# A change to a kernel

A Trainium2 kernel in raw Bass. Each change is traced through the code before it is run; then its result is given, and at the end why.

## The inputs

From the reference program:

~~~python
kernel_name = 'mk_seq_preln_d1_jaxref_r8_ea6a46'
_drawn_inputs = setup_inputs
def setup_inputs(seed: int=0):
    np.random.seed(seed)
    _w = jnp.asarray
    def _L0_attn_setup():
        import jax, jax.numpy as jnp
        import numpy as np
        NQ, NKV, HD, SW = (32, 8, 64, 64)
        QM = NQ // NKV
        def _rope_tables(L):
            inv_freq = (1.0 / 1024.0) ** jnp.linspace(0.0, 1.0, HD // 4)
            inv_freq = jnp.concatenate([inv_freq, jnp.zeros(HD // 4)])
            theta = jnp.arange(L, dtype=jnp.float32)[:, None] * inv_freq[None, :]
            return (jnp.cos(theta), jnp.sin(theta))
        def _apply_rope(x, cos, sin):
            x1, x2 = jnp.split(x, 2, axis=-1)
            return jnp.concatenate([x1 * cos + x2 * sin, -x1 * sin + x2 * cos], axis=-1)
        key = jax.random.key(seed)
        k1, k2, k3 = jax.random.split(key, 3)
        B, L, D = (1, 256, 256)
        x = jax.random.normal(k1, (B, L, D), jnp.float32)
        W_qkv = jax.random.normal(k2, (D, (NQ + 2 * NKV) * HD), jnp.float32) * 0.02
        W_out = jax.random.normal(k3, (NQ * HD, D), jnp.float32) * 0.02
        s = jnp.zeros((1, NKV, QM), jnp.float32)
        return {'x': x, 'W_qkv': W_qkv, 'W_out': W_out, 's': s}
    _L0_attn_in = _L0_attn_setup()
    def _L0_ffn_setup():
        import math
        import jax, jax.numpy as jnp
        import numpy as np
        NUM_EXPERTS = 8
        TOP_K = 2
        CAP_FACTOR = 1.25
        D_MODEL = 256
        D_HIDDEN = 1024
        B, S = (4, 256)
        key = jax.random.key(seed)
        ks = jax.random.split(key, 6)
        x = jax.random.normal(ks[0], (B, S, D_MODEL), dtype=jnp.float32)
        gating_w = jax.random.normal(ks[1], (D_MODEL, NUM_EXPERTS), dtype=jnp.float32) * (1.0 / math.sqrt(D_MODEL))
        w1 = jax.random.normal(ks[2], (NUM_EXPERTS, D_MODEL, D_HIDDEN), dtype=jnp.float32) * (1.0 / math.sqrt(D_MODEL))
        b1 = jnp.zeros((NUM_EXPERTS, D_HIDDEN), dtype=jnp.float32)
        w2 = jax.random.normal(ks[3], (NUM_EXPERTS, D_HIDDEN, D_MODEL), dtype=jnp.float32) * (1.0 / math.sqrt(D_HIDDEN))
        b2 = jnp.zeros((NUM_EXPERTS, D_MODEL), dtype=jnp.float32)
        return {'x': x, 'gating_w': gating_w, 'w1': w1, 'b1': b1, 'w2': w2, 'b2': b2}
    _L0_ffn_in = _L0_ffn_setup()
    _d = {'L0_attn_x': _L0_attn_in['x'], 'L0_attn_W_qkv': _L0_attn_in['W_qkv'], 'L0_attn_W_out': _L0_attn_in['W_out'], 'L0_attn_s': _L0_attn_in['s'], 'L0_ffn_gating_w': _L0_ffn_in['gating_w'], 'L0_ffn_w1': _L0_ffn_in['w1'], 'L0_ffn_b1': _L0_ffn_in['b1'], 'L0_ffn_w2': _L0_ffn_in['w2'], 'L0_ffn_b2': _L0_ffn_in['b2']}
    _x0 = _d['L0_attn_x']
    _d['L0_attn_x'] = jax.random.normal(jax.random.fold_in(jax.random.key(seed), 1), (4, 512, 256), dtype=_x0.dtype)
    del _x0
    return _d
def setup_inputs(seed=0):
    import zlib
    import numpy as np
    out = dict(_drawn_inputs(seed))
    spreads = {'L0_attn_s': (0.0, 0.1), 'L0_ffn_b1': (0.0, 0.1), 'L0_ffn_b2': (0.0, 0.1)}
    factors = {}
    for name, (base, spread) in spreads.items():
        noise = np.random.default_rng([zlib.crc32(name.encode()), seed]).standard_normal(out[name].shape)
        drawn = base * np.exp(spread * noise) if base else spread * noise
        out[name] = jnp.asarray(drawn.astype(out[name].dtype))
    for name, factor in factors.items():
        out[name] = (out[name] * factor).astype(out[name].dtype)
    return out
~~~

## The kernel

This version passes the check below. Parts that the changes do not touch are left out, as marked.

~~~python
from contextlib import ExitStack
import concourse.bass as bass
from concourse import mybir
from concourse.alu_op_type import AluOpType as ALU
F32 = mybir.dt.float32
F32R = mybir.dt.float32r
U32 = mybir.dt.uint32
ACT = mybir.ActivationFunctionType
AX = mybir.AxisListType.X
P = 128
B, L, D = 4, 512, 256
T = B * L
TILES = T // P
TPB = L // P
KC = D // P
NKV, QM, HD = 8, 4, 64
NQ = NKV * QM
GROUPS = B * NKV
BAND = 64
GW = QM * HD + 2 * HD
RH = HD // 4
PAIRS = QM // 2
UNITS = QM * TPB
E, HID, CAP, TOPK = 8, 1024, 640, 2
HC = HID // P
SLOTT = CAP // P
HALF = CAP // 2
EPS = 1e-5
# ... lines 29 to 33 left out
BLK = 32
QUADS = P // BLK
BLOCKS = L // BLK
KV, Q01, Q23 = 0, 1, 2
CHUNKS = 3
def moe_layer(nc, x, w_qkv, w_out, sink, gate_w, w1, b1, w2, b2, rope, out):
    ctx = ExitStack()
    with ctx:
# ... lines 42 to 44 left out
        def sem(name):
            return ctx.enter_context(nc.semaphore(name))
        def sb(name, shape, dt=F32, c=ctx):
            return c.enter_context(nc.sbuf_tensor(name, shape, dt))
        banks = [ctx.enter_context(nc.psum_tensor(f"bank{i}", [P, 512], F32)) for i in range(8)]
        FFN2 = banks[3:8]
        PV, SCORE, PROJ = banks[0:4], banks[4:7], banks[7]
# ... lines 52 to 56 left out
        LN_TILES = TILES - TPB
        x_sb = sb("x_sb", [P, TILES, D])
        identity = sb("identity", [P, P])
# ... lines 60 to 65 stand in the diff
        rstd = sb("rstd", [P, LN_TILES])
        rstd_late = sb("rstd_late", [P, LN_TILES])
        bias_late = sb("bias_late", [P, LN_TILES])
# ... lines 69 to 75 left out
        gate_cols = sb("gate_cols", [P, E])
# ... lines 77 to 95 left out
        s_const = sem("s_const")
        s_x_in = [None] + [sem(f"s_x_in{b}") for b in range(1, B)]
        s_w_in = [sem(f"s_w_in{i}") for i in range(2)]
        s_w_hi = sem("s_w_hi")
        s_w_lo = sem("s_w_lo")
# ... lines 101 to 106 left out
        s_small_in = sem("s_small_in")
# ... lines 108 to 111 left out
        s_ln = sem("s_ln")
        s_sink = sem("s_sink")
        s_denom = sem("s_denom")
# ... lines 115 to 118 left out
        s_std = sem("s_std")
        s_norm = sem("s_norm")
        s_norm_turned = sem("s_norm_turned")
        s_xT_hi = sem("s_xT_hi")
# ... lines 123 to 128 stand in the diff
        s_proj = sem("s_proj")
        s_proj_part = sem("s_proj_part")
        s_chunk_out = sem("s_chunk_out")
        s_swapped = [sem(f"s_swapped{i}") for i in range(CHUNKS)]
        s_rot = sem("s_rot")
        s_k_twice = sem("s_k_twice")
        s_v_turned = sem("s_v_turned")
        s_v_next = sem("s_v_next")
# ... lines 137 to 166 left out
        s_gate_cols = sem("s_gate_cols")
# ... lines 168 to 195 left out
        w_raw = [sb(f"w_raw{i}", [P, KC, GW], c=actx) for i in range(2)]
        w_hi = [sb(f"w_hi{i}", [P, KC, GW], F32R, c=actx) for i in range(2)]
        w_lo = [sb(f"w_lo{i}", [P, KC, GW], F32R, c=actx) for i in range(2)]
        xcur = [sb(f"xcur{i}", [P, 2, KC, L], F32R, c=actx) for i in range(2)]
        chunk_sb = [sb(f"chunk_sb{i}", [P, L], c=actx) for i in range(CHUNKS)]
        swap_sb = [sb(f"swap_sb{i}", [P, L], c=actx) for i in range(CHUNKS)]
        rope_sb = sb("rope_sb", [P, 2, L], c=actx)
# ... lines 203 to 208 left out
        v_next = sb("v_next", [P, TPB, HD], c=actx)
        qk_st = [sb(f"qk_st{i}", [P, PAIRS + 1, L], c=actx) for i in range(2)]
# ... lines 211 to 217 left out
        sink_exp = sb("sink_exp", [P, UNITS], c=actx)
# ... lines 219 to 223 left out
        ones, before = recip_wide[:, 0, 0:P], heads_sb[:, 0, 0:P]
# ... lines 225 to 260 left out
        CHUNK_OUT_AT = {-15: KV, -13: Q01, -5: Q23}
        TURN_V_AT, V_NEXT_AT = -8, -7
        ROT_AT = {2: Q23, -12: KV, -11: Q01}
        SPLIT_AT, SECOND_SPLIT_AT = -15, -10
        PV_AT, at = {}, 0
# ... lines 266 to 271 stand in the diff
        Y_FIRST_OUT_AT, Y_OUT_AT, RESIDUAL_AT = 30, 31, 38
        ODD_ORDER = (1, 0)
        LAST_RESIDUAL_AT = {29: 0, 31: 1}
# ... lines 275 to 293 left out
        TURN_X_AT, X2T_AT = {36: 0, 38: 1}, {37: 0, 39: 1}
        STATS_AT, VAR_AT = {36: 1, 37: 3, 38: 0, 39: 2}, 53
        IDS_AT = 41
# ... lines 297 to 305 stand in the diff
                                     gate_cols[:, :].unsqueeze(1).broadcast_to([P, TPB, E]), ALU.mult)
        def mark_chosen(eng):
            return eng.tensor_tensor(chosen[:, :, :], onehot[:, :, 0, :],
                                     onehot[:, :, 1, :], ALU.add)
        def weights_of(eng):
            return eng.tensor_tensor(xn2[:, :, D + 1:ROW], gates[:, :, :],
                                     top_sum[:, :].unsqueeze(2).broadcast_to([P, TPB, E]), ALU.mult)
        def pick(eng):
            return eng.tensor_tensor(picked[:, :, :, :], onehot[:, :, :, :],
# ... lines 315 to 320 stand in the diff
        LATE_RSTD_AT = {2 * UNITS + 5: 0, 7 * UNITS + 5: 1}
        LATE_PERIODS = [3, 4, 5, 6, 8, 9, 13, 14, 15, 16, 17, 22]
        LATE_NORM_AT = {p * UNITS + 2: i for i, p in enumerate(LATE_PERIODS)}
# ... lines 324 to 326 left out
        def xT_part(n, part):
            b, t = divmod(n, TPB)
            return xcur[b % 2][:, part, :, t * P:(t + 1) * P]
# ... lines 330 to 337 stand in the diff
            return PV[2] if last else PROJ
        def count_bank(last):
            return PV[3] if last else PROJ
        def chunk_cols(c):
            return slice(QM * HD, GW) if c == KV else slice((c - Q01) * P, (c - Q01) * P + P)
        block = ctx.enter_context(nc.Block())
        @block.sync
        def _(sp):
            for t in range(TPB):
                sp.dma_start(x_sb[:, t, :], x_rows[:, t, :]).then_inc(s_tile_in[t], 16)
            QW, KW = NQ * HD, NKV * HD
            w_rows = w_qkv.rearrange("(c p) n -> p c n", p=P)
            def load_w(g, j):
                if later(g - 1):
                    sp.wait_ge(s_w_lo, g - 1)
                k = g % NKV
                sp.dma_start(w_raw[j][:, :, 0:QM * HD],
                             w_rows[:, :, bass.ds(k * (QM * HD), QM * HD)]).then_inc(s_w_in[j], 16)
                sp.dma_start(w_raw[j][:, :, QM * HD:QM * HD + HD],
                             w_rows[:, :, bass.ds(k * HD + QW, HD)]).then_inc(s_w_in[j], 16)
                sp.dma_start(w_raw[j][:, :, QM * HD + HD:GW],
                             w_rows[:, :, bass.ds(k * HD + (QW + KW), HD)]).then_inc(s_w_in[j], 16)
            def swap_halves(g, c):
                q = g * CHUNKS + c
                sp.wait_ge(s_chunk_out, q + 1)
                for base in (0,) if c == KV else (0, HD):
                    for to, of in ((0, HD // 2), (HD // 2, 0)):
                        sp.dma_start(swap_sb[c][base + to:base + to + RH, :],
                                     chunk_sb[c][base + of:base + of + RH, :]).then_inc(s_swapped[c], 16)
            def k_twice(g, j):
                sp.wait_ge(s_rot, g * CHUNKS + 1)
                sp.dma_start(qk_st[j][HD:P, PAIRS, :], qk_st[j][0:HD, PAIRS, :]).then_inc(s_k_twice, 16)
            def v_out(g):
                sp.wait_ge(s_v_next, g + 1)
                if g > 0:
                    sp.wait_ge(s_v_in[(g - 1) % 2], ((g - 1) // 2 + 1) * (16 * QUADS))
                sp.dma_start(v_rows, v_next[:, :, :].rearrange("p t d -> p (t d)")).then_inc(s_v_out, 16)
            def v_in(g, j):
# ... lines 376 to 378 left out
                for a in range(QUADS):
                    sp.dma_start(v_quads[j][a * BLK:(a + 1) * BLK, :, :],
                                 v_rows.rearrange("(c j) n -> j c n", j=BLK)).then_inc(s_v_in[j], 16)
# ... lines 382 to 386 left out
            def recip_spread(g):
# ... lines 388 to 390 left out
                for p in range(PAIRS):
                    sp.dma_start(recip_wide[p * HD:(p + 1) * HD, :, :].rearrange("p a (c i) -> p a c i", i=BLK),
                                 recip_rows.rearrange("(x a c) i -> x a c i", x=1, a=QUADS)[:, :, p * 8:p * 8 + 8, :]
                                 .broadcast_to([HD, QUADS, 8, BLK])).then_inc(s_recip_in, 16)
            load_w(0, 0)
            sp.dma_start(rope_sb[:, :, :], rope).then_inc(s_small_in, 16)
            sp.dma_start(sink_all[:, :], sink.rearrange("a k m -> a (k m)").partition_broadcast(P)
# ... lines 398 to 406 stand in the diff
                sp.dma_start(out_rows[:, b * TPB:(b + 1) * TPB, :],
                             x_sb[:, b * TPB:(b + 1) * TPB, :]).then_inc(s_out_init, 16)
            for g in range(GROUPS - 1):
# ... lines 410 to 449 left out
        def _(pool):
# ... lines 451 to 456 left out
            nc.gpsimd.affine_select(out=identity[:, :], in_=identity[:, :], compare_op=ALU.not_equal, fill=1.0,
                                    base=0, pattern=[[-1, P]], channel_multiplier=1).then_inc(s_const, 1)
            for buf in swap_sb:
                nc.gpsimd.memset(buf[:, :], 0.0)
            own(nc.gpsimd.memset(x2T[:, 0:KC + 1, :], 0.0))
            nc.gpsimd.memset(x2T[:, KC, 0:1].bitcast(U32), int(NOWHERE)).then_inc(s_const, 1)
            def split(g, j, half):
# ... lines 464 to 475 stand in the diff
                                   pattern=[[-BLK, 2 * TPB - 1], [-P, QUADS], [-1, BLK]], base=P * a + (TPB - 1) * BLK,
                                   channel_multiplier=1, allow_small_or_imprecise_dtypes=True))
# ... lines 478 to 488 left out
            nc.gpsimd.tensor_copy(before_r[:, :], before[:, :]).then_inc(s_const, 1)
# ... lines 490 to 492 left out
            def rotate(g, j, c):
                q = g * CHUNKS + c
                rows = slice(0, HD) if c == KV else slice(0, P)
                pool.wait_ge(s_chunk_out, q + 1)
                pool.wait_ge(s_swapped[c], g * 32 if c == KV else g * 64 if c == Q01 else (g + 1) * 64)
                if c == KV and g > 1:
                    pool.wait_ge(s_scores, (g - 1) * UNITS)
                straight, swapped = chunk_sb[c][rows, :], swap_sb[c][rows, :]
                base = before_group + (q - Q23) * ROT_STEPS
                nc.gpsimd.tensor_tensor(straight, straight, rope_sb[rows, 0, :], ALU.mult).then_inc(s_pool, 1)
                nc.gpsimd.tensor_tensor(swapped, swapped, rope_sb[rows, 1, :], ALU.mult).then_inc(s_pool, 1)
                pool.wait_ge(s_pool, base + 2)
                if q == Q23:
                    pool.wait_ge(s_rot, Q23)
                nc.gpsimd.tensor_tensor(qk_st[j][rows, PAIRS if c == KV else c - Q01, :], straight, swapped,
                                        ALU.add).then_inc(s_rot, 1)
# ... lines 509 to 572 left out
            def add_rows(e):
# ... lines 574 to 576 left out
                for s in range(SLOTT):
                    pool.wait_ge(s_weighted, e * SLOTT + s + 1)
                    nc.gpsimd.indirect_dma_start(
                        out_tokens, bass.IndirectOffsetOnAxis(ap=slots[e % 2][:, s, D:D + 1].bitcast(U32), axis=0),
                        expert_sb[:, s, :], None, bounds_check=T - 1, oob_is_err=False,
                        compute_op=ALU.add).then_inc(s_added, 16)
# ... lines 583 to 589 left out
        def _(act):
            def square_root(part):
                nc.scalar.activation(std[:, part], var_eps[:, part], ACT.Sqrt).then_inc(s_std, 1)
            def root(n, part):
                act.wait_ge(s_var, n + 1)
                square_root(part)
            def norm_hi(n):
                act.wait_ge(s_norm_turned, n + 1)
                if n // TPB > 1:
                    act.wait_ge(s_proj, (n // TPB - 1) * NKV * CHUNKS)
                nc.scalar.activation(xT_part(n, 0), norm_bank(n)[:, 0:D].rearrange("p (c q) -> p c q", c=KC),
                                     ACT.Copy).then_inc(s_xT_hi, 1)
            def chunk_out(g, c):
                q = g * CHUNKS + c
# ... lines 604 to 619 stand in the diff
                    chunk_out(g, CHUNK_OUT_AT[n])
                if n == V_NEXT_AT:
                    v_copy(g)
                if 0 <= n < UNITS:
                    act.wait_ge(s_neg_max, g * UNITS + n + 1)
                    nc.scalar.activation(probs[(g * UNITS + n) % RING][:, :], probs[(g * UNITS + n) % RING][:, :], ACT.Exp,
                                         bias=neg_max[j][:, n:n + 1], scale=-1.0,
                                         accum_out=sums[j][:, n:n + 1]).then_inc(s_probs, 1)
                if n == Y_FIRST_OUT_AT and g < GROUPS - 1:
# ... lines 629 to 631 left out
                    nc.scalar.activation(y_sb[1][:, 1, :], PV[3][:, 0:D], ACT.Copy).then_inc(s_y_first_out, 1)
                if n == Y_OUT_AT and g < GROUPS - 1:
                    act.wait_ge(s_y, 2 * g + 2 + 1)
                    nc.scalar.activation(y_sb[1][:, 0, :], PV[1][:, 0:D], ACT.Copy).then_inc(s_y_out, 1)
                    if later(g):
                        act.wait_ge(s_residual, 2 * g)
                    for second in range(2):
                        ins = nc.scalar.activation(y_sb[0][:, second, :], PV[2 * second][:, 0:D], ACT.Copy)
                    ins.then_inc(s_y_out, 1)
                if n == SINK_AT:
                    act.wait_ge(s_sink_arg, g + 1)
# ... lines 643 to 657 stand in the diff
            def load_wo(k):
                for p in range(PAIRS):
                    act.dma_start(wo_sb[p * HD:(p + 1) * HD, 2 * k:2 * k + 2, :],
                                 w_out.rearrange("(k m d) n -> d k m n", m=QM, d=HD)[:, k, 2 * p:2 * p + 2, :]
# ... lines 662 to 675 left out
            def w2_split(e, half):
                if half == 0:
                    act.wait_ge(s_w2_in, e * 16 + 16)
                    if e == 0:
                        act.wait_ge(s_rot, GROUPS * CHUNKS)
                    if e > 1:
                        act.wait_ge(s_expert, (e - 1) * SLOTT)
                rows = slice(half * (HC // 2), (half + 1) * (HC // 2))
# ... lines 684 to 686 left out
            def act_ahead(m):
                if m == W1_IN_AT:
                    act.wait_ge(s_proj, GROUPS * CHUNKS)
# ... lines 690 to 692 left out
                if m in W1_HI_AT:
                    w1_split(0, W1_HI_AT[m])
                if m in W2_HI_AT:
# ... lines 696 to 702 stand in the diff
                    zero_rows(m // UNITS)
                if m in LATE_STD_AT:
                    root(1 + LATE_STD_AT[m], LATE_PARTS[LATE_STD_AT[m]])
                if m in LATE_NORM_AT:
# ... lines 707 to 709 left out
                    nc.scalar.activation(xn1, x_sb[:, TPB + i, :], ACT.Identity,
                                         bias=bias_late[:, i:i + 1], scale=rstd_late[:, i:i + 1]).then_inc(s_norm, 1)
# ... lines 712 to 714 left out
            def norm2(b, t):
# ... lines 716 to 719 left out
                nc.scalar.activation(xn2[:, t, 0:D], x_sb[:, b * TPB + t, :], ACT.Identity,
                                     bias=norm_bias[:, t:t + 1], scale=rstd[:, t:t + 1]).then_inc(s_norm2, 1)
            def act_route(r, b, last):
# ... lines 723 to 728 stand in the diff
                    act.wait_ge(s_zero_rows, 16 * E)
                    nc.scalar.activation(x2T[:, half * 4:half * 4 + 4, :],
                                         turned_bank(half, last)[:, :].rearrange("p (c q) -> p c q", c=4),
                                         ACT.Copy).then_inc(s_x2T, 1)
                if r in NORM2_AT and not last:
# ... lines 734 to 741 left out
                if r == WEIGHTS_AT and last:
                    norm2(b, 0)
                    act.wait_ge(s_neg_top, b + 1)
                    nc.scalar.activation(gates[:, :, :], gates[:, :, :], ACT.Exp).then_inc(s_gate_exp, 1)
# ... lines 746 to 748 left out
            act.wait_ge(s_residual, 2 * GROUPS)
            act.wait_ge(s_b1_turned, 1)
            nc.scalar.activation(b1_sb[:, :, :], PV[3][:, 0:E * HC].rearrange("p (e c) -> p e c", e=E),
                                 ACT.Copy).then_inc(s_b1, 1)
# ... lines 753 to 759 left out
            def relus(e):
                for c in range(HC):
# ... lines 762 to 765 left out
                    for half in range(2):
                        ins = nc.scalar.activation(hidden[c % 2][:, half * HALF:(half + 1) * HALF],
                                                   banks[4 + 2 * (c % 2) + half][:, 0:HALF], ACT.Relu,
                                                   bias=b1_sb[:, e, c:c + 1])
# ... lines 770 to 786 left out
        def _(dve):
# ... lines 788 to 816 left out
            def dve_step(n, g, j):
# ... lines 818 to 856 left out
                if n in LAST_RESIDUAL_AT and g == GROUPS - 1:
# ... lines 858 to 861 left out
                    nc.vector.tensor_tensor(x_sb[:, t:t + 2, :], x_sb[:, t:t + 2, :],
                                            PV[half][:, :].rearrange("p (t d) -> p t d", t=2),
                                            ALU.add).then_inc(s_residual, 1)
                    if half == 1:
                        dve.wait_ge(s_norm2, (B - 1) * TPB)
                        for a in range(TPB):
                            if a % 2 == 0:
# ... lines 869 to 874 stand in the diff
                normalise(n, n)
            for n in range(TPB):
# ... lines 877 to 897 stand in the diff
            def dve_route(r, b, last):
                def step(ins):
                    route_steps[0] += 1
                    ins.then_inc(s_route, 1)
                    dve.wait_ge(s_route, route_steps[0])
                if r in STATS_AT and not last:
# ... lines 904 to 906 left out
                    dve.wait_ge(s_residual, b * (2 * NKV) + (2 * NKV - t % 2))
# ... lines 908 to 913 left out
                if r == CENTRE_AT:
                    dve.wait_ge(s_logits, b + 1)
                    dve.wait_ge(s_mean_part, b + 1)
                    nc.vector.tensor_tensor(logits[:, :, :], logits_bank(last)[:, 0:TPB * E].rearrange("p (t e) -> p t e", e=E),
                                            mean_part[:, :, :], ALU.subtract).then_inc(s_centred, 1)
# ... lines 919 to 960 left out
                if r == PICK_AT:
                    dve.wait_ge(s_place, b + 1)
                    pick(nc.vector).then_inc(s_picked, 1)
                    if not last:
                        nc.vector.tensor_tensor(slot_base[:, :], slot_base[:, :], batch_total[:, :],
                                                ALU.add).then_inc(s_slot_base, 1)
                if r == INDICES_AT:
# ... lines 968 to 972 left out
                    nc.vector.scalar_tensor_tensor(scatter_idx[:, :].rearrange("p (t c) -> p t c", c=TOPK),
                                                   full[:, :, :], NOWHERE, slot_f[:, :, :],
                                                   ALU.mult, ALU.add).then_inc(s_routed, 1)
                if r == WEIGHTS_AT:
                    dve.wait_ge(s_gate_exp, b * TPB + (1 if last else TPB))
                    if last:
                        step(nc.vector.tensor_reduce(gate_sum[:, :], gates[:, :, :], AX, ALU.add))
                        step(nc.vector.tensor_tensor(mean_part[:, :, :], gates[:, :, :], chosen[:, :, :].bitcast(F32), ALU.mult))
                        step(nc.vector.tensor_reduce(top_sum[:, :], mean_part[:, :, :], AX, ALU.add))
                    step(nc.vector.scalar_tensor_tensor(top_sum[:, :], gate_sum[:, :], 1e-8, top_sum[:, :], ALU.mult, ALU.add))
                    nc.vector.reciprocal(top_sum[:, :], top_sum[:, :]).then_inc(s_top_inv, 1)
                    if later(b):
# ... lines 985 to 1004 stand in the diff
                    i = LATE_STATS_AT[m]
                    dve.wait_ge(s_x_in[1 + i // TPB], 16)
                    ln(nc.vector.bn_stats(stats[:, i, :], x_sb[:, TPB + i, :]))
                    ln(nc.vector.bn_aggr(mean_var[:, i, :], stats[:, i, :]))
                if m in LATE_VAR_AT:
                    var_of(LATE_PARTS[LATE_VAR_AT[m]])
                if m in LATE_RSTD_AT:
                    i = LATE_RSTD_AT[m]
                    part = LATE_PARTS[i]
# ... lines 1014 to 1016 left out
                    nc.vector.tensor_copy(rstd_late[:, part], rstd[:, part]).then_inc(s_late, 1)
            all_periods(dve, dve_step, dve_route, dve_ahead)
            def slots_split(e):
                for c in range(3):
                    n0, n1 = c * 512, min(KC * CAP, c * 512 + 512)
                    dve.wait_ge(s_slots_hi, e * 3 + (c + 1))
                    nc.vector.tensor_tensor(slots_lo[:, n0:n1], banks[c][:, 0:n1 - n0],
                                            slots_hi[:, n0:n1].bitcast(F32), ALU.subtract).then_inc(s_slots_lo, 1)
            def hidden_split(e):
                if later(e):
                    dve.wait_ge(s_expert, e * SLOTT)
                for c in range(HC):
# ... lines 1029 to 1032 left out
                    nc.vector.tensor_tensor(hidden_lo[:, c, :], hidden[c % 2][:, :],
                                            hidden_hi[:, c, :].bitcast(F32), ALU.subtract).then_inc(s_hidden_lo, 1)
            def rows_out(e):
                if later(e):
                    dve.wait_ge(s_added, e * SLOTT * 16)
                for s in range(SLOTT):
                    dve.wait_ge(s_expert, e * SLOTT + (s + 1))
                    nc.vector.tensor_tensor(expert_sb[:, s, :], FFN2[s][:, 0:D],
                                            b2_sb[:, e, :], ALU.add).then_inc(s_expert_sb, 1)
# ... lines 1042 to 1049 left out
        def _(pe):
            start_ahead(pe, "pe")
            pe.wait_ge(s_const, 2)
            def turn_norm(n):
                pe.wait_ge(s_norm, n + 1)
                for kc in range(KC):
                    ins = nc.tensor.transpose(norm_bank(n)[:, kc * P:(kc + 1) * P],
                                              xn2[:, n, kc * P:(kc + 1) * P] if n < TPB else xn1[:, kc * P:(kc + 1) * P],
                                              identity[:, :])
                ins.then_inc(s_norm_turned, 1)
            def pe_ahead(m):
                if m in LATE_TURN_AT:
                    pe.wait_ge(s_chunk_out, (m // UNITS + 1) * CHUNKS + Q01 + 1)
# ... lines 1063 to 1076 stand in the diff
                if second:
                    pe.wait_ge(s_proj_part, g * 2)
                else:
                    pe.wait_ge(s_w_lo, g + 1)
                    pe.wait_ge(s_xT_lo, (g // NKV + 1) * TPB)
                    pe.wait_ge(s_chunk_out, g * CHUNKS)
                    if g > 2:
                        pe.wait_ge(s_y_first_out, g - 2)
                for kc in range(KC):
                    for m, (part, w) in enumerate([(0, w_hi[j]), (1, w_hi[j]), (0, w_lo[j])]):
                        for p in range(2):
                            c, rows = (KV, Q01)[(p + second) % 2], slice(p * HD, (p + 1) * HD)
                            ins = nc.tensor.matmul(chunk_bank(c)[:, :], w[rows, kc, chunk_cols(c)],
                                                   xcur[g // NKV % 2][rows, part, kc, :],
                                                   start=(second == 0 and kc == 0 and m == 0),
                                                   stop=(second == 1 and kc == KC - 1 and m == 2))
# ... lines 1093 to 1099 stand in the diff
                    pe.wait_ge(s_centred, g // NKV)
                if g % NKV == 5 and g > NKV:
                    pe.wait_ge(s_place, g // NKV)
# ... lines 1103 to 1115 stand in the diff
                    U = g * UNITS + n
                    if n == 0:
                        pe.wait_ge(s_rot, g * CHUNKS + Q01 + 1)
                        pe.wait_ge(s_k_twice, g * 16 + 16)
                    if n == UNITS // 2:
                        pe.wait_ge(s_rot, g * CHUNKS + Q23 + 1)
                    if later(U - 1):
                        pe.wait_ge(s_neg_max, U - 1)
                    for hh in range(2):
                        half = slice(hh * HD, (hh + 1) * HD)
                        nc.tensor.matmul(SCORE[SCORE_OF[n // 2][hh]][:, :], qk_st[j][half, h // 2, t * P:(t + 1) * P],
                                         qk_st[j][half, PAIRS, :], start=True, stop=True).then_inc(s_scores, 1)
# ... lines 1128 to 1134 stand in the diff
                        if later(2 * g):
                            pe.wait_ge(s_y_out, 2 * g)
                        if g + 2 < GROUPS:
                            pe.wait_ge(s_chunk_out, (g + 2) * CHUNKS + KV + 1)
                    for blk in PV_AT[n]:
                        c, d = divmod(blk, TPB)
                        for a in range(QUADS):
                            rows = slice(a * BLK, (a + 1) * BLK)
                            for p in range(PAIRS):
                                ins = nc.tensor.matmul(PV[a][p * HD:(p + 1) * HD, 0:2 * P],
                                                       v_quads[j][rows, d, c * HD:(c + 1) * HD],
                                                       probs_t[j][rows, blk, p * 2 * P:(p + 1) * 2 * P],
# ... lines 1147 to 1152 stand in the diff
                    project(g, j, PROJ_AT[n])
                if n in Y_AT:
                    half = Y_AT[n]
                    pe.wait_ge(s_heads, 2 * g + (half if g == GROUPS - 1 else 1) + 1 + 1)
                    if g < NKV and half == 0:
                        pe.wait_ge(s_wo_in[g % 2], (g // 2 + 1) * (16 * PAIRS))
# ... lines 1159 to 1165 left out
                    else:
                        if half == 1:
                            pe.wait_ge(s_y_part, 2 * g + 2)
                        for second in (half, 1 - half):
                            for h in range(2):
                                for p in range(PAIRS):
                                    a, rows = 2 * second + (p + half) % 2, slice(p * HD, (p + 1) * HD)
                                    ins = nc.tensor.matmul(
                                        PV[a][:, 0:D], heads_sb[rows, a, h * P:(h + 1) * P],
                                        wo_sb[rows, (g % NKV) * 2 + h, :],
                                        start=(half == 0 and h == 0), stop=(half == 1 and h == 1))
                                    if h == 1 and half == 0 and second == 1:
                                        ins.then_inc(s_y_part, 1)
                                    if h == 1 and half == 1:
# ... lines 1180 to 1197 stand in the diff
                    if last:
                        pe.wait_ge(s_heads, 2 * GROUPS + 1)
                    else:
                        pe.wait_ge(s_chunk_out, (b * NKV + NKV + 3) * CHUNKS + Q01 + 1)
                    if half == 1 and not last:
                        pe.wait_ge(s_x2T, 2 * b + 1)
                    pe.wait_ge(s_residual, b * (2 * NKV) + (2 * NKV - 1 + half if last else 2 * NKV))
# ... lines 1205 to 1210 left out
                if r == LOGITS_AT:
                    if last:
                        pe.wait_ge(s_heads, 2 * GROUPS + 1)
                    else:
                        pe.wait_ge(s_chunk_out, (b * NKV + NKV + 4) * CHUNKS + Q01 + 1)
# ... lines 1216 to 1222 left out
                if r == COUNT_AT:
                    pe.wait_ge(s_chosen, b + 1)
                    if last:
                        pe.wait_ge(s_heads, 2 * GROUPS + 1)
                    else:
                        pe.wait_ge(s_chunk_out, (b * NKV + NKV + 5) * CHUNKS + Q01 + 1)
# ... lines 1229 to 1235 left out
                    if not last:
                        ins = nc.tensor.matmul(count_bank(last)[:, TPB * E:2 * TPB * E].rearrange("p (t e) -> p t e", e=E),
                                               ones_r[:, :], chosen[:, :, :], start=True, stop=True)
                    ins.then_inc(s_prefix, 1)
            all_periods(pe, pe_step, pe_route, pe_ahead)
            pe.wait_ge(s_bias_in, 32)
# ... lines 1242 to 1248 stand in the diff
                    pe.wait_ge(s_slots_lo, e * 3)
                    pe.wait_ge(s_hidden, e * HC)
                for m in range(KC * SLOTT):
                    kc, s = divmod(m, SLOTT)
# ... lines 1253 to 1323 left out
~~~

## The check

Each version is built for the chip and then run in the instruction-level simulator with its race detector on. The run must end, and the outputs must be finite and agree with the reference within bounds. A version can fail by a data race, a semaphore race, a deadlock, NaN or inf, wrong values, a read of memory that it has not written, or a refusal by the build. The simulator fills memory that was never written with NaN and refuses most reads of bytes that still belong to an earlier tile.

## Change 1, to the kernel above

~~~diff
--- before.py
+++ after.py
@@ -60,6 +60,7 @@
         stats = sb("stats", [P, LN_TILES, 6])
         mean_var = sb("mean_var", [P, LN_TILES, 2])
         var_eps = sb("var_eps", [P, LN_TILES])
+        eps_col = sb("eps_col", [P, 1])
         std = sb("std", [P, LN_TILES])
         rstd0 = sb("rstd0", [P, LN_TILES])
         newton = sb("newton", [P, LN_TILES])
@@ -123,6 +124,9 @@
         s_xT_lo = sem("s_xT_lo")
         s_late = sem("s_late")
         s_turn = sem("s_turn")
+        s_eps = sem("s_eps")
+        s_w_first = sem("s_w_first")
+        s_shifted = sem("s_shifted")
         s_ahead = sem("s_ahead")
         s_mask = sem("s_mask")
         s_tile_in = [sem(f"s_tile_in{t}") for t in range(TPB)]
@@ -266,6 +270,7 @@
         for n, blocks in [(20, 5), (22, 5), (24, 6)]:
             PV_AT[n] = range(at, at + blocks)
             at += blocks
+        WARM_AT = (4, 6, 12, 14)
         SINK_AT, DENOM_AT, RECIP_AT = 15, 16, 17
         HEADS_AT = 25
         Y_AT = {28: 0, 30: 1}
@@ -297,9 +302,9 @@
         LOGITS_AT, MEAN_PART_AT, STD_AT, CENTRE_AT = 52, 53, 53, 54
         TOP_AT, INDEX_AT = 56, 57
         ONEHOT_AT, COUNT_AT, RSTD_AT, PLACE_AT = 69, 70, 70, 71
-        NORM2_AT, GATE_EXP_AT = {84: 0, 86: 1, 101: 2, 103: 3}, {85: (0, 1), 87: (2, 3)}
-        PICK_AT, INDICES_AT, WEIGHTS_AT = 85, 86, 101
-        SCATTER_AT = {105: (0, 1), 115: (2, 3, 4, 5), 121: (6, 7)}
+        NORM2_AT, GATE_EXP_AT = {84: 0, 85: 1, 87: 2, 88: 3}, {71: (0, 1), 73: (2, 3)}
+        PICK_AT, INDICES_AT, WEIGHTS_AT = 85, 86, 86
+        SCATTER_AT = {99: (0, 1), 105: (2, 3), 115: (4, 5), 121: (6, 7)}
         ROUTE_STEPS = 122
         def mean_part_of(eng):
             return eng.tensor_tensor(mean_part[:, :, :], mean_var[:, 0:TPB, 0].unsqueeze(2).broadcast_to([P, TPB, E]),
@@ -315,6 +320,7 @@
                                      prefix[:, :, :].unsqueeze(2).broadcast_to([P, TPB, TOPK, E]), ALU.mult)
         LATE_STATS_AT = {10: 0, 13: 1, UNITS + 3: 2, UNITS + 4: 3}
         LATE_STATS_AT |= {(2 + i // 2) * UNITS + 6 + i % 2: TPB + i for i in range(2 * TPB)}
+        GATE_COLS_AT = 7
         LATE_PARTS = [slice(0, TPB), slice(TPB, LN_TILES)]
         LATE_VAR_AT = {UNITS + 5: 0, 6 * UNITS + 5: 1}
         LATE_STD_AT = {UNITS + 5: 0, 6 * UNITS + 7: 1}
@@ -330,8 +336,10 @@
         NORM_BANKS = banks[0:4]
         def norm_bank(n):
             return NORM_BANKS[n] if n < TPB else PROJ
-        def chunk_bank(c):
-            return PV[3] if c == KV else PROJ
+        def chunk_bank(c, g=1):
+            return PV[3] if c == KV else PV[1] if c == Q23 and g == 0 else PROJ
+        def turned_v_bank(g):
+            return PV[0] if g == 0 else PROJ
         def turned_bank(half, last):
             return PV[2 + half] if last else PROJ
         def logits_bank(last):
@@ -398,9 +406,9 @@
                          .rearrange("p a n -> p (a n)")).then_inc(s_sink_in, 16)
             sp.dma_start(gate_sb[:, :, :], gate_w.rearrange("(c p) e -> p c e", p=P)).then_inc(s_gate_in, 16)
             load_w(1, 1)
+            swap_halves(0, Q23)
             v_out(0)
             v_in(0, 0)
-            swap_halves(0, Q23)
             load_w(2, 0)
             def out_init(b):
                 sp.wait_ge(s_residual, (b + 1) * 2 * NKV)
@@ -464,12 +472,18 @@
                 pool.wait_ge(s_w_in[j], half * 48 + 48)
                 if later(g - 1):
                     pool.wait_ge(s_proj, (g - 1) * CHUNKS)
-                nc.gpsimd.tensor_copy(w_hi[j][:, :, :], w_raw[j][:, :, :]).then_inc(s_w_hi, 1)
+                if g > 1:
+                    nc.gpsimd.tensor_copy(w_hi[j][:, :, :], w_raw[j][:, :, :]).then_inc(s_w_hi, 1)
                 pool.wait_ge(s_w_hi, g + 1)
                 if g == 0:
                     pool.wait_ge(s_norm, TPB)
-                nc.gpsimd.tensor_tensor(w_lo[j][:, :, :], w_raw[j][:, :, :], w_hi[j][:, :, :].bitcast(F32),
-                                        ALU.subtract).then_inc(s_w_lo, 1)
+                    for c in (KV, Q01, Q23):
+                        nc.gpsimd.tensor_tensor(w_lo[j][:, :, chunk_cols(c)], w_raw[j][:, :, chunk_cols(c)],
+                                                w_hi[j][:, :, chunk_cols(c)].bitcast(F32),
+                                                ALU.subtract).then_inc(s_w_lo if c == Q23 else s_w_first, 1)
+                else:
+                    nc.gpsimd.tensor_tensor(w_lo[j][:, :, :], w_raw[j][:, :, :], w_hi[j][:, :, :].bitcast(F32),
+                                            ALU.subtract).then_inc(s_w_lo, 1)
             pool.wait_ge(s_const, 2)
             for a in range(QUADS):
                 own(nc.gpsimd.iota(mask[a * BLK:(a + 1) * BLK, :].rearrange("p (t c j) -> p t c j", c=QUADS, j=BLK),
@@ -604,16 +618,16 @@
                 act.wait_ge(s_proj, q + 1 if g == 0 or c == Q23 else g * CHUNKS + 2)
                 if g > 0:
                     act.wait_ge(s_rot, q - CHUNKS + 1)
-                if c == Q23:
+                if c == Q23 and g > 0:
                     act.wait_ge(s_v_turned, g + 1)
                 nc.scalar.activation(chunk_sb[c][:, :].rearrange("p (c a i) -> p a c i", a=QUADS, i=BLK),
-                                     chunk_bank(c)[:, :].rearrange("p (a c i) -> p a c i", a=QUADS, i=BLK),
+                                     chunk_bank(c, g)[:, :].rearrange("p (a c i) -> p a c i", a=QUADS, i=BLK),
                                      ACT.Copy).then_inc(s_chunk_out, 1)
             def v_copy(g):
                 act.wait_ge(s_v_turned, g + 1)
                 if g > 0:
                     act.wait_ge(s_v_out, g * 16)
-                nc.scalar.activation(v_next[:, :, :], PROJ[:, 0:TPB * HD].rearrange("p (c d) -> p c d", d=HD),
+                nc.scalar.activation(v_next[:, :, :], turned_v_bank(g)[:, 0:TPB * HD].rearrange("p (c d) -> p c d", d=HD),
                                      ACT.Copy).then_inc(s_v_next, 1)
             def act_step(n, g, j):
                 if n in CHUNK_OUT_AT:
@@ -643,15 +657,35 @@
                     if later(g):
                         act.wait_ge(s_denom, g)
                     nc.scalar.activation(sink_exp[:, :], sink_arg[:, :], ACT.Exp).then_inc(s_sink_exp, 1)
-            root(0, slice(0, TPB))
+            def w_high(j):
+                act.wait_ge(s_w_in[j], 48)
+                nc.scalar.activation(w_hi[j][:, :, :], w_raw[j][:, :, :], ACT.Copy).then_inc(s_w_hi, 1)
+            def spread(rows):
+                return rows.rearrange("p (c a i) -> p a c i", a=QUADS, i=BLK)
+            def taken(rows):
+                return rows.rearrange("p (a c i) -> p a c i", a=QUADS, i=BLK)
+            def shifted_out(c):
+                act.wait_ge(s_proj, c + 1)
+                for h in (0,) if c == KV else (0, HD):
+                    for to, of in ((h, h + HD // 2), (h + HD // 2, h)):
+                        ins = nc.scalar.activation(spread(swap_sb[c][to:to + HD // 2, :]),
+                                                   taken(chunk_bank(c, 0)[of:of + HD // 2, :]), ACT.Copy)
+                return ins
+            act.wait_ge(s_ln, 2 * TPB)
+            act.wait_ge(s_eps, 1)
+            nc.scalar.activation(std[:, 0:TPB], mean_var[:, 0:TPB, 1], ACT.Sqrt, bias=eps_col[:, 0:1]).then_inc(s_std, 1)
+            w_high(0)
+            act.wait_ge(s_const, 2)
+            nc.scalar.activation(sink_exp[:, 0:1], identity[:, 0:1], ACT.Exp)
             for n in range(TPB):
                 norm_hi(n)
-            act.wait_ge(s_const, 1)
-            nc.scalar.activation(sink_exp[:, 0:1], identity[:, 0:1], ACT.Exp)
-            chunk_out(0, KV)
-            chunk_out(0, Q01)
+            w_high(1)
+            shifted_out(KV).then_inc(s_shifted, 1)
+            nc.scalar.activation(spread(chunk_sb[KV][HD:P, :]), taken(chunk_bank(KV)[HD:P, :]),
+                                 ACT.Copy).then_inc(s_chunk_out, 1)
+            shifted_out(Q01).then_inc(s_chunk_out, 1)
+            chunk_out(0, Q23)
             v_copy(0)
-            chunk_out(0, Q23)
             def load_x(b):
                 act.dma_start(x_sb[:, b * TPB:(b + 1) * TPB, :],
                              x_rows[:, b * TPB:(b + 1) * TPB, :]).then_inc(s_x_in[b], 16)
@@ -696,7 +730,7 @@
                     w2_split(0, W2_HI_AT[m])
                 if m in X_LOAD_AT:
                     load_x(X_LOAD_AT[m])
-                if m < NKV * UNITS and m % UNITS == 8:
+                if m < NKV * UNITS and m % UNITS == 9:
                     load_wo(m // UNITS)
                 if m < E * UNITS and m % UNITS == 13:
                     act.wait_ge(s_const, 2)
@@ -723,6 +757,9 @@
                 if r == (X2T_LAST + 1 if last else STD_AT):
                     act.wait_ge(s_var, b + 4)
                     square_root(slice(0, TPB))
+                    if last:
+                        act.wait_ge(s_denom, GROUPS)
+                        nc.scalar.activation(sink_exp[:, 0:1], identity[:, 0:1], ACT.Exp)
                 if r in X2T_AT:
                     half = X2T_AT[r]
                     act.wait_ge(s_x_turned, b * 2 + half + 1)
@@ -869,6 +906,7 @@
                                 dve.wait_ge(s_residual, 2 * g + a // 2 + 1)
                             ln(nc.vector.bn_stats(stats[:, a, :], x_sb[:, (B - 1) * TPB + a, :]))
                             ln(nc.vector.bn_aggr(mean_var[:, a, :], stats[:, a, :]))
+            nc.vector.memset(eps_col[:, :], EPS).then_inc(s_eps, 1)
             nc.vector.memset(recip[:, :], 0.0)
             layernorm(0, 0, TPB)
             for n in range(TPB):
@@ -877,21 +915,22 @@
                 norm_lo(n)
             def rotate(c):
                 rows = slice(0, HD) if c == KV else slice(0, P)
-                dve.wait_ge(s_chunk_out, c + 1)
-                chunk, turned = chunk_sb[c], swap_sb[c]
-                for h in range(0, rows.stop, HD):
-                    for to, of in ((h, h + HD // 2), (h + HD // 2, h)):
-                        ins = nc.vector.tensor_tensor(turned[to:to + HD // 2, :], chunk[of:of + HD // 2, :],
-                                                      rope_sb[of:of + HD // 2, 1, :], ALU.mult)
-                ins.then_inc(s_turn, 1)
-                dve.wait_ge(s_turn, 2 * c + 1)
-                nc.vector.tensor_tensor(chunk[rows, :], chunk[rows, :], rope_sb[rows, 0, :], ALU.mult).then_inc(s_turn, 1)
+                chunk, swapped = chunk_sb[c][rows, :], swap_sb[c][rows, :]
+                dve.wait_ge(s_proj, c + 1)
+                nc.vector.tensor_tensor(chunk.rearrange("p (c a i) -> p a c i", a=QUADS, i=BLK),
+                                        chunk_bank(c)[rows, :].rearrange("p (a c i) -> p a c i", a=QUADS, i=BLK),
+                                        rope_sb[rows, 0, :].rearrange("p (c a i) -> p a c i", a=QUADS, i=BLK),
+                                        ALU.mult).then_inc(s_turn, 1)
+                if c == KV:
+                    dve.wait_ge(s_shifted, 1)
+                else:
+                    dve.wait_ge(s_chunk_out, Q01 + 1)
+                nc.vector.tensor_tensor(swapped, swapped, rope_sb[rows, 1, :], ALU.mult).then_inc(s_turn, 1)
                 dve.wait_ge(s_turn, 2 * c + 2)
                 if c == KV:
-                    nc.vector.tensor_tensor(qk_st[0][HD:P, PAIRS, :], chunk[rows, :], turned[rows, :],
-                                            ALU.subtract).then_inc(s_k_twice, 16)
-                nc.vector.tensor_tensor(qk_st[0][rows, PAIRS if c == KV else c - Q01, :], chunk[rows, :],
-                                        turned[rows, :], ALU.subtract).then_inc(s_rot, 1)
+                    nc.vector.tensor_tensor(qk_st[0][HD:P, PAIRS, :], chunk, swapped, ALU.add).then_inc(s_k_twice, 16)
+                nc.vector.tensor_tensor(qk_st[0][rows, PAIRS if c == KV else c - Q01, :], chunk, swapped,
+                                        ALU.add).then_inc(s_rot, 1)
             dve.wait_ge(s_sink_in, 16)
             nc.vector.tensor_scalar(sink_neg[:, :], sink_all[:, :], -1.0, None, ALU.mult).then_inc(s_sink, 1)
             dve.wait_ge(s_sink, 1)
@@ -985,20 +1024,20 @@
                         dve.wait_ge(s_scattered, b * (16 * TPB * TOPK))
                     dve.wait_ge(s_top_inv, b + 1)
                     weights_of(nc.vector).then_inc(s_weights, 1)
+            dve.wait_ge(s_small_in, 16)
+            rotate(KV)
+            rotate(Q01)
             dve.wait_ge(s_ahead, 1)
             nc.vector.tensor_scalar(mask_ge[:, :], mask[:, :], 0.0, MASKED, ALU.is_ge, ALU.mult).then_inc(s_mask, 1)
             dve.wait_ge(s_mask, 1)
             nc.vector.scalar_tensor_tensor(mask[:, :], mask[:, :], float(BAND), mask_ge[:, :],
                                            ALU.is_lt, ALU.mult).then_inc(s_mask, 1)
-            dve.wait_ge(s_small_in, 16)
-            dve.wait_ge(s_const, 2)
-            rotate(KV)
-            rotate(Q01)
-            dve.wait_ge(s_gate_cols, 1)
-            nc.vector.tensor_copy(gate_cols[:, :], PV[2][:, 0:E])
             dve.wait_ge(s_mask, 2)
             dve.wait_ge(s_const, 3)
             def dve_ahead(m):
+                if m == GATE_COLS_AT:
+                    dve.wait_ge(s_gate_cols, 1)
+                    nc.vector.tensor_copy(gate_cols[:, :], PV[2][:, 0:E])
                 if m in LATE_LO_AT:
                     norm_lo(TPB + LATE_LO_AT[m])
                 if m in LATE_STATS_AT:
@@ -1063,14 +1102,14 @@
                     turn_norm(TPB + LATE_TURN_AT[m])
             def project(g, j, c):
                 q = g * CHUNKS + c
-                if c == KV:
-                    pe.wait_ge(s_w_lo, g + 1)
-                    pe.wait_ge(s_xT_lo, (g // NKV + 1) * TPB)
-                if c == Q23:
+                if g == 0:
+                    pe.wait_ge(s_w_lo if c == Q23 else s_w_first, 1 if c == Q23 else c + 1)
+                    pe.wait_ge(s_xT_lo, TPB)
+                else:
                     pe.wait_ge(s_v_next, g + 1)
                 for kc in range(KC):
                     for m, (part, w) in enumerate([(0, w_hi[j]), (1, w_hi[j]), (0, w_lo[j])]):
-                        ins = nc.tensor.matmul(chunk_bank(c)[:, :], w[:, kc, chunk_cols(c)], xcur[g // NKV % 2][:, part, kc, :],
+                        ins = nc.tensor.matmul(chunk_bank(c, g)[:, :], w[:, kc, chunk_cols(c)], xcur[g // NKV % 2][:, part, kc, :],
                                                start=(kc == 0 and m == 0), stop=(kc == KC - 1 and m == 2))
                 ins.then_inc(s_proj, 1)
             def project_pair(g, j, second):
@@ -1093,7 +1132,7 @@
                             if kc == KC - 1 and m == 2:
                                 ins.then_inc((s_proj_part, s_proj)[second], 1)
             def turn_v(g):
-                pe.wait_ge(s_chunk_out, g * CHUNKS + Q01 + 1)
+                pe.wait_ge(s_chunk_out, g * CHUNKS + (Q01 if g > 0 else KV) + 1)
                 if g % NKV == 3 and g > NKV:
                     pe.wait_ge(s_x2T, 2 * (g // NKV))
                 if g % NKV == 4 and g > NKV:
@@ -1103,13 +1142,13 @@
                 if g - 1 in LATE_PERIODS:
                     pe.wait_ge(s_xT_lo, TPB + LATE_PERIODS.index(g - 1) + 1)
                 for c in range(TPB):
-                    ins = nc.tensor.transpose(PROJ[:, c * HD:(c + 1) * HD],
+                    ins = nc.tensor.transpose(turned_v_bank(g)[:, c * HD:(c + 1) * HD],
                                               chunk_sb[KV][HD:P, c * P:(c + 1) * P],
                                               identity[HD:P, HD:P])
                 ins.then_inc(s_v_turned, 1)
-            def keep_warm(count):
+            def keep_warm(count, bank, with_rows):
                 for _ in range(count):
-                    nc.tensor.matmul(PROJ[:, :], identity[:, :], x_sb[:, 0:2, :], start=True, stop=True)
+                    nc.tensor.matmul(bank[:, :], identity[:, :], with_rows, start=True, stop=True)
             def pe_step(n, g, j):
                 if 0 <= n < UNITS and n % 2 == 0:
                     h, t = head_tile(n)
@@ -1128,7 +1167,7 @@
                 if n in PV_AT:
                     if PV_AT[n][0] == 0 and g == GROUPS - 1:
                         pe.wait_ge(s_chunk_out, GROUPS * CHUNKS)
-                        keep_warm(2)
+                        keep_warm(2, PROJ, x_sb[:, 0:2, :])
                     if PV_AT[n][0] == 0:
                         pe.wait_ge(s_turned, g * (UNITS // 2) + UNITS // 2)
                         pe.wait_ge(s_v_in[j], (g // 2) * (16 * QUADS) + 16 * QUADS)
@@ -1147,6 +1186,9 @@
                                                        start=(blk == 0), stop=(blk == BLOCKS - 1))
                     if blk == BLOCKS - 1:
                         ins.then_inc(s_pv, 1)
+                if g == 0 and n in WARM_AT:
+                    pe.wait_ge(s_v_next, 1)
+                    keep_warm(1, PV[0], x_sb[:, 0:2, :])
                 if n in PROJ_PAIR_AT:
                     project_pair(g, j, PROJ_PAIR_AT[n])
                 if n in PROJ_AT:
@@ -1180,18 +1222,18 @@
                                         ins.then_inc((s_y, s_y_high)[second], 1)
                 if n == TURN_V_AT:
                     turn_v(g)
+            keep_warm(3, SCORE[0], swap_sb[0][:, :])
             for n in range(TPB):
                 turn_norm(n)
-            project(0, 0, KV)
-            project(0, 0, Q01)
-            turn_v(0)
-            project(0, 0, Q23)
+            for c in (KV, Q01, Q23):
+                project(0, 0, c)
             pe.wait_ge(s_gate_in, 16)
             pe.wait_ge(s_const, 3)
             pe.wait_ge(s_xT_lo, TPB)
             for kc in range(KC):
                 ins = nc.tensor.matmul(PV[2][:, 0:E], ones[:, :], gate_sb[:, kc, :], start=(kc == 0), stop=(kc == KC - 1))
             ins.then_inc(s_gate_cols, 1)
+            turn_v(0)
             def pe_route(r, b, last):
                 if r in TURN_X_AT:
                     half = TURN_X_AT[r]
@@ -1242,7 +1284,7 @@
             pe.wait_ge(s_place, B)
             nc.tensor.transpose(PV[3][:, 0:E * HC], b1_rows[:, :], identity[0:E * HC, 0:E * HC]).then_inc(s_b1_turned, 1)
             pe.wait_ge(s_scattered, 16 * TILES * TOPK)
-            keep_warm(2)
+            keep_warm(2, PROJ, x_sb[:, 0:2, :])
             def turn_slots(e):
                 pe.wait_ge(s_slots_in[e % 2], (e // 2) * 16 + 16)
                 if later(e):
~~~

### Trace

1. The hunks, in order.
   - Hunks 1, 2: new `eps_col` [P,1] and semaphores `s_eps`, `s_w_first`, `s_shifted`.
   - Hunks 3 to 5: `WARM_AT`, route steps moved, `GATE_COLS_AT = 7`.
   - Hunk 6: `chunk_bank` gains `g` (Q23 of group 0 in PV[1]); `turned_v_bank(0)` is PV[0].
   - Hunk 7: SP issues `swap_halves(0, Q23)` before `v_out(0)`.
   - Hunk 8: Pool makes `w_hi` only for g > 1, and splits group 0's `w_lo` in three.
   - Hunks 9, 10: ACT start-up: `w_high`, `shifted_out`, Sqrt with an eps bias, early Exp.
   - Hunks 11, 12: `load_wo` at 9; an extra Exp in the last route.
   - Hunks 13 to 15: DVE memset of `eps_col`; `rotate` reads PSUM directly and runs before the mask work; the gate copy moves to m = 7.
   - Hunks 16 to 21: PE waits, `turn_v`, `keep_warm` with bank and operand, new start order.

2. Does Sqrt see finished statistics? ACT waits `s_ln` at 2*TPB = 8 and `s_eps` at 1. The printed use of `ln` counts one `bn_stats` and one `bn_aggr` per tile, so four tiles make 8. `layernorm`'s own body is left out. `eps_col` is memset before that call, with its own increment. The input [P,4] is strided by 2, the bias is [P,1] SBUF, and the output is [P,4]: legal. Closed as far as printed.

3. Can `s_w_hi` be met by different increments? ACT gives 1 and 2 through `w_high(0)` and `w_high(1)`. Pool's `split(0)` waits for 1 and `split(1)` for 2; Pool increments only from g = 2, after having waited for 2. Each `w_high` waits for 48, the three DMAs of its buffer. `load_w(1, 1)` stands on SP before `swap_halves`, so ACT's wait for `s_w_in[1]` does not depend on ACT. No cycle.

4. `w_lo` of group 0: `chunk_cols` gives 256:384, 0:128 and 128:256, which cover GW = 384. Pool increments `s_w_first` to 1, then 2, and `s_w_lo` to 1 for Q23. PE waits for 1, 2, and then `s_w_lo` 1. The counts agree. `load_w(2, 0)` overwrites `w_raw[0]` after `s_w_lo` 1, and ACT's read of it came before `s_w_hi` 1, for which Pool waited.

5. Start-up banks. Norm turns use PV[0..3]. `project(0,0,c)` waits for `s_xT_lo` at 4, so those readers are done. KV goes to PV[3], Q01 to PROJ, Q23 to PV[1], the gate to PV[2], and `turn_v(0)` to PV[0]. `keep_warm(3, SCORE[0], swap_sb[0][:, :])` follows `pe.wait_ge(s_const, 2)`, which Pool raises after the `swap_sb` memsets; 512 columns fill one bank. ACT overwrites `swap_sb[0]` only after `s_proj` 1, later on PE's queue. These close.

6. Does `shifted_out` hold the right values? It places the other 32 rows of each 64-row head, KV in rows 0:64 only, in the spread order that `chunk_out` uses. The old DVE code multiplied `chunk[of]` by `rope[of]` and subtracted; Pool multiplies the swapped rows by rope of `rows` and adds. The new DVE code follows Pool's form. The DMAs of later groups rewrite only RH = 16 rows per half. The other rows hold swapped times rope's second plane, which is sin 0 = 0 where `inv_freq` is zero, so they stay zero. Values agree.

7. `s_chunk_out` for group 0: the KV copy of rows HD:P gives 1, `shifted_out(Q01)` gives 2, and `chunk_out(0, Q23)` gives 3. `turn_v(0)` needs 1, DVE's Q01 needs 2, and `swap_halves(0, Q23)` needs 3. `v_copy(0)` follows Q23 on ACT, and its `s_v_turned` comes from a PE step needing only `s_gate_in` and `s_const` 3. `s_turn` runs 1 to 4 against waits 2 and 4. Nothing waits in a circle here.

8. Who reads PV[3] after the KV projection? DVE: `dve.wait_ge(s_proj, c + 1)` and then `chunk_bank(c)[rows, :]`, rows 0:64. ACT: `act.wait_ge(s_proj, c + 1)` and then `chunk_bank(c, 0)[of:of + HD // 2, :]` for of = 32 and 0, the same rows of the same bank. Both waits are met by the same increment, `s_proj` = 1. Is there an edge between the two reads? DVE's `s_shifted` wait stands after its PSUM read. ACT waits for nothing from DVE between them. None orders them.

9. Are two reads harmless? No byte is written, so ordinary data dependence would allow them. The Trainium skill's page on PSUM says that any two different engines on one bank and one 32-partition quadrant at the same time collide, ScalarE reads with VectorE reads included; the reads mostly return wrong data. The banks are not arbitrated. Here quadrants 0 and 1 of PV[3] are shared.

10. Could the schedule keep them apart? ACT's earlier work is `norm_hi` and `w_high(1)`; DVE's is `norm_lo` and the sink scaling. Both then stop at `s_proj` 1, which needs all `norm_lo` work and six matmuls. `w_high(1)` may delay ACT, but no semaphore makes it do so. The pattern repeats with c = Q01: both wait for `s_proj` 2 and read PROJ rows 0:128, all four quadrants. DVE waits for `s_chunk_out` 2 only after its PROJ read.

11. Do later PE writes wait for DVE's new reads? `project_pair(1, ...)` writes PV[3] and PROJ after `s_chunk_out` 3, which counts ACT only. DVE's reads are covered by `s_rot` 2, which PE awaits at n = 0 of group 0. The contents of `PROJ_PAIR_AT` and the order of groups inside a step are left out, so whether the pair comes after that wait stays open. `chunk_out` of group 1 waits for `s_rot`, which closes the SBUF side.

12. Remaining places. The gate copy at m = 7 reads PV[2]; PE's next printed write of PV[2] is at n = 20, after PE's n = 14 wait for `s_neg_max` 13. The DVE lines that raise that count are left out. `WARM_AT` waits for `s_v_next` 1, so ACT has left PV[0]. In the last route the extra Exp waits for `s_denom` at GROUPS; whether `sink_exp` is reused by then depends on left-out allocations. The moved route steps put Pool's first scatter at 99, after the weights at 86.

13. Ranking. The first fault met is the pair of unordered reads of PV[3] by ACT and DVE, repeated on PROJ. By the skill's rule this is a PSUM bank conflict. A detector that counts only pairs containing a write would let it through, and then the counts and values above mostly close. The unprinted place of `project_pair(1)` is a second, weaker risk of the same kind. The forecast is a bank conflict, with real doubt over whether read against read is reported.

Verdict before the run: it fails with a data race (chance of passing: 46 in 100).

### Result

The version failed with a data race.

~~~text
PsumBankConflict: PSUM bank conflict (core 0): Activation READ(bank3) and the earlier DVE READ(bank3) both use PSUM bank 3, partitions 32-63, and nothing orders them: the earlier instruction is DVE instruction #26 and engine Activation is only synchronized with DVE instructions through #24.
Prior Instruction I-5245 : DVE TensorTensor wait:S[s_proj]>=1 out=[dt.float32@chunk_sb0_set:[[512, 64], [32, 4], [128, 4], [1, 32]]] in=[dt.float32@bank3_set:[[512, 64], [1, 512]], dt.float32@rope_sb_set:[[1024, 64], [32, 4], [128, 4], [1, 32]]] op=AluOpType.mult  update:S[s_turn]++1
Current Instruction I-2764 : ACT Activation wait:S[s_proj]>=1 out=[dt.float32@swap_sb0_set:[[512, 32], [32, 4], [128, 4], [1, 32]]] in=[dt.float32@bank3_set+16384:[[512, 32], [1, 512]], 0, 1, 0] func=ActivationFunctionType.Copy 
~~~

## Trying a fix

Step 8 found it: DVE #26 and ACT's `shifted_out(KV)` read bank 3, partitions 32-63, both released by `s_proj` 1. DVE must await ACT's reads first, also for PROJ (step 10). Step 11's open `project_pair(1, ...)` write gets an `s_rot` wait.

~~~diff
--- before.py
+++ after.py
@@ -918,12 +918,12 @@
                 chunk, swapped = chunk_sb[c][rows, :], swap_sb[c][rows, :]
                 dve.wait_ge(s_proj, c + 1)
+                if c == KV:
+                    dve.wait_ge(s_shifted, 1)
+                else:
+                    dve.wait_ge(s_chunk_out, Q01 + 1)
                 nc.vector.tensor_tensor(chunk.rearrange("p (c a i) -> p a c i", a=QUADS, i=BLK),
                                         chunk_bank(c)[rows, :].rearrange("p (a c i) -> p a c i", a=QUADS, i=BLK),
                                         rope_sb[rows, 0, :].rearrange("p (c a i) -> p a c i", a=QUADS, i=BLK),
                                         ALU.mult).then_inc(s_turn, 1)
-                if c == KV:
-                    dve.wait_ge(s_shifted, 1)
-                else:
-                    dve.wait_ge(s_chunk_out, Q01 + 1)
                 nc.vector.tensor_tensor(swapped, swapped, rope_sb[rows, 1, :], ALU.mult).then_inc(s_turn, 1)
                 dve.wait_ge(s_turn, 2 * c + 2)
@@ -1120,4 +1120,6 @@
                     pe.wait_ge(s_xT_lo, (g // NKV + 1) * TPB)
                     pe.wait_ge(s_chunk_out, g * CHUNKS)
+                    if g == 1:
+                        pe.wait_ge(s_rot, Q01 + 1)
                     if g > 2:
                         pe.wait_ge(s_y_first_out, g - 2)
~~~

`s_shifted` 1 and `s_chunk_out` 2 follow ACT's reads of the shared quadrants, so DVE's reads come after them; ACT's remaining KV copy uses rows 64:128, other quadrants. PE's new wait needs only the two start-up rotations, which need no later PE work, so no cycle appears. No count changes. The first fault may still hide another in left-out lines or in the moved route steps. Chance of passing: 77 in 100.

The patched version passed the check.

The patched version passed; it was not run on a chip. The moved waits cure both pairs of reads and give up the overlap of each DVE read of PSUM with the `shifted_out` copies of the same bank. The word "must" in the try is too strong: an edge from DVE's read to ACT's `shifted_out` would also have ordered each pair. The added `s_rot` wait guards against an order that depends on the left-out `PROJ_PAIR_AT`: it is a guess, may add order that was not needed, and no run tested it alone.

## Why change 1 failed

The deciding rule is the Trainium skill's PSUM page: two different engines on one bank and one 32-partition quadrant at the same time collide, read against read included. Before the change, ACT alone read these projections out of PSUM; DVE's `rotate` read `chunk_sb` in SBUF after `s_chunk_out`.

A chip would be harmed where the two reads overlap in time: the skill measured an error notification and mostly wrong data for colliding readers.

The trace in hindsight. The forecast before the run was right. Step 8 decided it, with step 9 supplying the rule.

Step 1 is false in "Hunks 16 to 21": the diff has 22 hunks, and the PE group is 16 to 22. Step 7 is false in "needing only `s_gate_in` and `s_const` 3": `turn_v(0)` also awaits `s_chunk_out` 1, and before it PE awaits `s_xT_lo` 4; ACT raises that `s_chunk_out` earlier, so no cycle follows.

Steps 2, 5, 6, 11 and 12 rest partly on left-out lines; for step 5 they are the body of `norm_lo`. The result settles step 13's doubt: read against read is reported. The PROJ pair of step 10 is ordered in the patched version. Step 11's question about `project_pair(1)` stays unanswered for the failing version, because the patched version adds a wait there.

To carry over. When a change lets a second engine read a PSUM result directly, compare the bank and the 32-partition quadrants of both engines' reads, and require that semaphores order them, directly or through other waits, where they share a quadrant of one bank, even if neither writes; waiting for the same matmul increment orders neither against the other.
